# A change to a kernel

A Trainium2 kernel in Tile for eight cores. Each change is traced through the code before it is run; then its result is given, and at the end why.

## The inputs

From the reference program:

~~~python
kernel_name = 'mk_flamingo_gated_d1_seqx_r4_4439c9'
~~~

The reference program's inputs, by name, type and shape, before any split over the cores:

~~~text
x: bfloat16 [4, 512, 512]
ctx_2048: bfloat16 [4, 512, 512]
g_xattn: bfloat16 [1]
g_ffn: bfloat16 [1]
L0_ffn_Wa: bfloat16 [512, 1536]
L0_ffn_Wp: bfloat16 [512, 512]
L0_ffn_w_std: bfloat16 [16]
L0_ffn_w_rec: bfloat16 [16]
~~~

## The kernel

This version passes the check below.

~~~python
import contextlib
import functools
import numpy as np
import ml_dtypes
import concourse.bass as bass
from concourse import mybir
from concourse.libnrt import PhysicalAddress, get_dma_mask_from_physical, logical_to_physical_core_id
ALU = mybir.AluOpType
ACT = mybir.ActivationFunctionType
AX = mybir.AxisListType
BF = mybir.dt.bfloat16
F16 = mybir.dt.float16
F32 = mybir.dt.float32
I32 = mybir.dt.int32
I16 = mybir.dt.int16
POOL = mybir.EngineType.Pool
SP = mybir.EngineType.SP
SUM_LO, SUM_HI = 1e-28, 1e28
RND = float(1.5 * 2**30)
def input_shard_spec():
    return {
        "x": (("core_a", "core_b"), None, None),
        "ctx_2048": (("core_a", "core_b"), "hbm", None),
    }
def _const_table():
    t = np.zeros((128, 512), np.float32)
    p = np.arange(128)
    t[:, 0:128] = np.eye(128)
    t[:, 128:256] = p[:, None] <= p[None, :]
    for h in range(16):
        mine = p // 32 == h % 4
        t[h, 256:384] = mine & (p % 32 < 24)
        t[h, 384:512] = mine & (p % 32 >= 24)
    return t.astype(ml_dtypes.bfloat16)
def _half_table():
    t = np.zeros((2, 16, 10), np.float32)
    for m in range(2):
        for i in range(8):
            t[m, 8 * m + i, i // 4] = 1.0
            t[m, 8 * m + i, 2 + i] = 1.0
    return t.reshape(32, 10).astype(ml_dtypes.bfloat16)
@functools.cache
def _phys(logical, node):
    return logical_to_physical_core_id(logical, node, trn_type="TRN2")
@functools.cache
def _mask(a, b):
    return get_dma_mask_from_physical(a, b)
def _route(arm, r):
    lg = arm.logical
    dst = _phys(lg - lg % 8 + r, arm.node_id_4)
    pa = PhysicalAddress.from_phys(dst)
    m = _mask(arm.pa.phys, dst)
    return dict(pid=pa.pnc, routing_id=pa.rid, dma_engine_mask=m), bin(m).count("1")
def kernel(tc, ins, outs):
    nc = tc.nc
    v, s, g, pe = nc.vector, nc.scalar, nc.gpsimd, nc.tensor
    out = outs[0]
    ctab = nc.inline_tensor(_const_table(), name="ctab")
    htab = nc.inline_tensor(_half_table(), name="htab")
    s.preload_act_table_set("natural_log_exp_and_others")
    h = nc.sync.snap(nc.sync.partition_id() % 2)
    with tc.sbuf_pool(name="sb", bufs=1) as sb, tc.psum_pool(name="ps", bufs=1) as ps:
        def psA(dt=F32, shape=(128, 512)):
            return ps.tile(list(shape), dt, tag="A", bufs=6, name="A")
        def psO(dt, shape):
            return ps.tile(list(shape), dt, tag="O", bufs=2, name="O")
        def T(shape, dt, name):
            return sb.tile(list(shape), dt, name=name)
        wqr = T([128, 2, 4, 256], BF, "wqr")
        xnr = [T([128, 2, 4, 128], BF, f"xnr{a}") for a in range(2)]
        xr = T([128, 2, 2, 256], BF, "xr")
        yr = [T([128, 2, 2, 256], BF, "yrA"), T([128, 2, 2, 128], BF, "yrC"), T([128, 2, 2, 128], BF, "yrD")]
        ev = [T([128, 8, 256], BF, f"ev{t}") for t in range(4)]
        flags = T([1, 8, 32], F32, "flags")
        cb = T([128, 512], BF, "cb")
        hs = T([16, 10], BF, "hs")
        xt = T([128, 2, 512], BF, "xt")
        ct = T([128, 2, 512], BF, "ct")
        wqk = T([128, 4, 2, 192], BF, "wqk")
        wlo = T([128, 4, 2, 64], BF, "wlo")
        wv = T([128, 4, 256], BF, "wv")
        wp = T([128, 4, 256], BF, "wp")
        gg = T([128, 2], BF, "gg")
        wsr = T([16, 2], BF, "wsr")
        c_in = ins["ctx_2048"][0].rearrange("(j p) d -> j p d", p=128)
        x_in = ins["x"][0].rearrange("(a two p) d -> two a p d", two=2, p=128)
        wa_in = ins["L0_ffn_Wa"].rearrange("(k p) c -> p k c", p=128)
        for j in range(2):
            s.dma_start(out=ct[:, j], in_=c_in[j])
        s.dma_start(out=cb[:], in_=ctab[:])
        for a in range(2):
            nc.sync.dma_start(out=xt[:, a], in_=x_in[bass.ds(h, 1), a][0])
        nc.sync.dma_start(out=gg[:, 0:1], in_=ins["g_xattn"][:].unsqueeze(0).to_broadcast([128, 1]))
        nc.sync.dma_start(out=gg[:, 1:2], in_=ins["g_ffn"][:].unsqueeze(0).to_broadcast([128, 1]))
        nc.sync.dma_start(out=wsr[:, 0:1], in_=ins["L0_ffn_w_std"][:].unsqueeze(1))
        nc.sync.dma_start(out=wsr[:, 1:2], in_=ins["L0_ffn_w_rec"][:].unsqueeze(1))
        nc.sync.dma_start(out=hs[:], in_=htab.rearrange("(h p) c -> h p c", h=2)[bass.ds(h, 1)][0])
        for i in range(2):
            nc.sync.dma_start(out=wlo[:, :, i], in_=wa_in[:, :, 1280 + 128 * i:1408 + 128 * i][:, :, bass.ds(h * 64, 64)])
        for i in range(2):
            nc.sync.dma_start(out=wqk[:, :, i], in_=wa_in[:, :, 384 * i:384 * i + 384][:, :, bass.ds(h * 192, 192)])
        nc.sync.dma_start(out=wv[:], in_=wa_in[:, :, 768:1280][:, :, bass.ds(h * 256, 256)])
        ident = cb[:, 0:128]
        cst = T([128, 4], F32, "cst")
        v.memset(cst[:, 1:2], 1e-5)
        VA = T([128, 4, 8, 33], BF, "VA")
        g.memset(VA[:, :, :, 32:33], 1.0)
        tg = T([128, 2], F32, "tg")
        tg1 = T([128, 1], F32, "tg1")
        with tc.collective(
            replica_groups=[list(range(8))], sems=12,
            shared_outs=[wqr[:], flags[:], xr[:], *[t[:] for t in (*xnr, *yr, *ev)]],
        ) as cc:
            def send(parts, engines=(POOL,)):
                for arm in tc.SwitchCoreId(list(engines)):
                    k = arm.logical % 8
                    total = {}
                    for sem, dst, src, r, acq in parts(k & 1, k):
                        kw, inc = _route(arm, r)
                        cc.remote_dma(dst, src, remote_sem=cc.sems[sem], **kw)
                        total.setdefault(sem, [0, acq])[0] += inc
                    for sem, (inc, acq) in total.items():
                        cc.wait_inc(cc.sems[sem], inc, acquire=[acq])
            ms = contextlib.ExitStack()
            ms.enter_context(tc.manual_schedule(engines={mybir.EngineType.DVE, mybir.EngineType.Activation, mybir.EngineType.PE, POOL}))
            am = T([128, 8], BF, "am")
            am1 = T([8, 1], F32, "am1")
            amB = T([8, 128], BF, "amB")
            wq, wdq = (T([128, 4, 2], F32, n) for n in ("wq", "wdq"))
            wh = T([128, 4, 2, 128], F16, "wh")
            wo = T([128, 4, 2, 128], BF, "wo")
            st = T([128, 4, 6], F32, "st")
            mv = T([128, 2, 2], F32, "mv")
            nm = T([128, 2], F32, "nm")
            rs = T([128, 2], F32, "rs")
            xm = T([128, 2, 512], F32, "xm")
            ax, xs, xq, xdq = (T([128, 2, 4], F32, n) for n in ("ax", "xs", "xq", "xdq"))
            xh = T([128, 2, 512], F16, "xh")
            xb = T([128, 2, 512], BF, "xb")
            u16 = T([16, 1], F32, "u16")
            uB = T([16, 128], BF, "uB")
            u8 = T([128, 8], F32, "u8")
            wc = T([16, 2], F32, "wc")
            r16 = T([16, 2, 2], BF, "r16")
            qs = T([128, 2], F32, "qs")
            wh8 = T([128, 4, 2, 8, 32], BF, "wh8")
            df = T([128, 4, 8, 8], F32, "df")
            b4 = lambda ap: ap.rearrange("p (b c) -> p b c", b=4)
            f4 = lambda ap: ap.rearrange("p k j c -> p (k j) c")
            bc = lambda ap: ap.rearrange("p k j -> p (k j)").unsqueeze(2).to_broadcast([128, 4, 128])
            hd = lambda ap: ap.rearrange("p k (h d) -> p k h d", h=8)
            def busy(n):
                scr = psO(F32, (128, 512))
                for _ in range(n):
                    pe.matmul(scr[:], lhsT=ident, rhs=cb[:], start=True, stop=True)
            def rnd(ap):
                w = ap.bitcast(I16)
                v.tensor_scalar(out=w, in0=w, scalar1=RND, scalar2=RND, op0=ALU.add, op1=ALU.subtract)
            def deq_w(eng, e):
                eng.tensor_tensor(out=f4(wo[:, 2 * e:2 * e + 2]), in0=f4(wh[:, 2 * e:2 * e + 2]), in1=bc(wdq[:, 2 * e:2 * e + 2]), op=ALU.mult)
            def deq_x(eng, a):
                eng.tensor_tensor(out=b4(xb[:, a]), in0=b4(xh[:, a]), in1=xdq[:, a].unsqueeze(2).to_broadcast([128, 4, 128]), op=ALU.mult)
            def center(a):
                s.activation(out=xm[:, a], in_=xt[:, a], func=ACT.Identity, bias=nm[:, a:a + 1])
            def rstd(a):
                s.activation(out=rs[:, a:a + 1], in_=mv[:, a, 1:2], func=ACT.Ln, bias=cst[:, 1:2])
                s.activation(out=rs[:, a:a + 1], in_=rs[:, a:a + 1], func=ACT.Exp, scale=-0.5)
            def amax_x(a):
                v.tensor_reduce(out=ax[:, a], in_=b4(xm[:, a]), axis=AX.X, op=ALU.max, apply_absolute_value=True)
            g.tensor_scalar(out=u16[:], in0=wsr[:, 1:2], scalar1=0.1, scalar2=None, op0=ALU.is_gt)
            g.tensor_scalar(out=wc[:], in0=wsr[:], scalar1=1e-8, scalar2=None, op0=ALU.max)
            g.tensor_copy(out=uB[:], in_=u16[:].to_broadcast([16, 128]))
            for i in range(2):
                g.tensor_scalar(out=r16[:, i], in0=hs[:, 0:2], scalar1=wc[:, i:i + 1], scalar2=None, op0=ALU.mult)
            for j in range(2):
                v.tensor_reduce(out=am[:, 4 * j:4 * j + 4], in_=b4(ct[:, j]), axis=AX.X, op=ALU.max, apply_absolute_value=True)
            wT = [psA(BF, (128, 2, 2, 128)) for _ in range(2)]
            for j in range(2):
                for kb in range(4):
                    pe.transpose(wT[kb // 2][:, kb % 2, j], ct[:, j, kb * 128:kb * 128 + 128], ident)
            amT = psA(BF, (8, 128))
            pe.transpose(amT[:], am[:], ident)
            v.bn_stats(out=st[:, 0], in_=xt[:, 0])
            v.tensor_reduce(out=am1[:], in_=amT[:], axis=AX.X, op=ALU.max)
            v.bn_aggr(out=mv[:, 0], in_=st[:, 0])
            v.tensor_copy(out=amB[:], in_=am1[:].to_broadcast([8, 128]))
            v.tensor_scalar(out=nm[:, 0:1], in0=mv[:, 0, 0:1], scalar1=-1.0, scalar2=None, op0=ALU.mult)
            amP = psA(F32, (128, 8))
            pe.matmul(amP[:], lhsT=amB[:], rhs=cb[0:8, 0:8], start=True, stop=True)
            busy(8)
            pu = psO(F32, (128, 8))
            pe.matmul(pu[:], lhsT=uB[:], rhs=hs[:, 2:10], start=True, stop=True)
            psc = psO(F32, (128, 2))
            for i in range(2):
                pe.matmul(psc[:], lhsT=cb[0:16, 256 + 128 * i:384 + 128 * i], rhs=r16[:, i], start=i == 0, stop=i == 1)
            busy(3)
            center(0)
            rstd(0)
            v.bn_stats(out=st[:, 1], in_=xt[:, 1])
            v.tensor_scalar(out=wdq[:].rearrange("p k j -> p j k"), in0=amP[:].rearrange("p (j k) -> p j k", j=2),
                            scalar1=1e-6, scalar2=256.0 / 448.0, op0=ALU.max, op1=ALU.mult)
            v.bn_aggr(out=mv[:, 1], in_=st[:, 1])
            v.reciprocal(out=wq[:], in_=wdq[:])
            v.tensor_scalar(out=nm[:, 1:2], in0=mv[:, 1, 0:1], scalar1=-1.0, scalar2=None, op0=ALU.mult)
            v.tensor_tensor(out=f4(wh[:, 0:2]), in0=f4(wT[0][:]), in1=bc(wq[:, 0:2]), op=ALU.mult)
            for kb in range(2, 4):
                for j in range(2):
                    s.activation(out=wh[:, kb, j], in_=wT[1][:, kb - 2, j], func=ACT.Copy, scale=wq[:, kb, j:j + 1])
            rnd(wh[:, 0:2])
            deq_w(g, 0)
            rnd(wh[:, 2:4])
            s.activation(out=tg[:], in_=gg[:], func=ACT.Exp, scale=2.0)
            for kb in range(2, 4):
                for j in range(2):
                    s.activation(out=wo[:, kb, j], in_=wh[:, kb, j], func=ACT.Copy, scale=wdq[:, kb, j:j + 1])
            s.activation(out=wp[:, 0, 0:1], in_=wdq[:, 0, 0:1], func=ACT.Copy)
            nc.sync.dma_start(out=wp[:], in_=ins["L0_ffn_Wp"].rearrange("(k p) c -> p k c", p=128)[:, :, bass.ds(h * 256, 256)])
            flat = wo[:].rearrange("p k j c -> p (k j c)")
            send(lambda m, k: [(0, wqr[:, m].rearrange("p k c -> p (k c)"), flat, r, wqr[:]) for r in (k ^ 1, k)])
            center(1)
            rstd(1)
            amax_x(0)
            v.tensor_scalar(out=tg[:], in0=tg[:], scalar1=1.0, scalar2=None, op0=ALU.add)
            v.tensor_scalar(out=xs[:, 0], in0=ax[:, 0], scalar1=rs[:, 0:1], scalar2=1e-4, op0=ALU.mult, op1=ALU.max)
            v.reciprocal(out=tg[:], in_=tg[:])
            v.reciprocal(out=xq[:, 0], in_=xs[:, 0])
            v.tensor_scalar(out=tg[:], in0=tg[:], scalar1=-2.0, scalar2=1.0, op0=ALU.mult, op1=ALU.add)
            v.tensor_scalar(out=xq[:, 0], in0=xq[:, 0], scalar1=rs[:, 0:1], scalar2=448.0 / 256.0, op0=ALU.mult, op1=ALU.mult)
            v.tensor_scalar(out=tg1[:], in0=tg[:, 0:1], scalar1=256.0 / 448.0, scalar2=None, op0=ALU.mult)
            v.tensor_tensor(out=b4(xh[:, 0]), in0=b4(xm[:, 0]), in1=xq[:, 0].unsqueeze(2).to_broadcast([128, 4, 128]), op=ALU.mult)
            v.tensor_scalar(out=xdq[:, 0], in0=xs[:, 0], scalar1=tg1[:], scalar2=None, op0=ALU.mult)
            rnd(xh[:, 0])
            deq_x(v, 0)
            amax_x(1)
            v.tensor_scalar(out=xs[:, 1], in0=ax[:, 1], scalar1=rs[:, 1:2], scalar2=1e-4, op0=ALU.mult, op1=ALU.max)
            v.reciprocal(out=xq[:, 1], in_=xs[:, 1])
            v.tensor_scalar(out=xq[:, 1], in0=xq[:, 1], scalar1=rs[:, 1:2], scalar2=448.0 / 256.0, op0=ALU.mult, op1=ALU.mult)
            v.tensor_scalar(out=xdq[:, 1], in0=xs[:, 1], scalar1=tg1[:], scalar2=None, op0=ALU.mult)
            s.activation(out=u8[:], in_=pu[:], func=ACT.Copy)
            s.activation(out=qs[:], in_=psc[:], func=ACT.Copy, scale=float(1 / np.sqrt(32.0)))
            v.tensor_tensor(out=b4(xh[:, 1]), in0=b4(xm[:, 1]), in1=xq[:, 1].unsqueeze(2).to_broadcast([128, 4, 128]), op=ALU.mult)
            ql, kl = hd(wlo[:, :, 0]), hd(wlo[:, :, 1])
            ub = u8[:].unsqueeze(1).unsqueeze(3).to_broadcast([128, 4, 8, 8])
            g.tensor_tensor(out=df[:], in0=kl, in1=ql, op=ALU.subtract)
            g.tensor_copy(out=wh8[:, :, 0, :, 0:24], in_=hd(wqk[:, :, 0]))
            g.tensor_copy(out=wh8[:, :, 1, :, 0:24], in_=hd(wqk[:, :, 1]))
            g.tensor_tensor(out=df[:], in0=df[:], in1=ub, op=ALU.mult)
            for i in (1, 0):
                g.tensor_tensor(out=wh8[:, :, i, :, 24:32], in0=(ql, kl)[i], in1=df[:], op=(ALU.add, ALU.subtract)[i])
            xqT = T([128, 2, 4, 128], BF, "xqT")
            x1 = T([128, 2, 512], BF, "x1")
            xn = T([128, 2, 512], BF, "xn")
            xno = T([128, 2, 4, 128], BF, "xno")
            mv2 = T([128, 2, 2], F32, "mv2")
            rs2 = T([128, 2], F32, "rs2")
            def transposes(src, e):
                pt = psA(BF, (128, 2, 128))
                for kb in range(2):
                    pe.transpose(pt[:, kb], src[:, (2 * e + kb) * 128:(2 * e + kb) * 128 + 128], ident)
                return pt
            p1s = [psA(), psA()]
            def turn1(a):
                pe.matmul(p1s[a][:], lhsT=ident, rhs=xt[:, a], start=True, stop=False)
                for e in range(2):
                    pt = transposes(xb[:, a], e)
                    s.activation(out=xqT[:, a, 2 * e:2 * e + 2], in_=pt[:], func=ACT.Copy)
            def xattn(a):
                for kb in range(4):
                    pe.matmul(p1s[a][:], lhsT=xqT[:, a, kb], rhs=wqr[:, :, kb], start=False, stop=kb == 3)
            def stats2(a):
                v.bn_stats(out=st[:, 2 + a], in_=p1s[a][:])
            def rstd2(a):
                v.bn_aggr(out=mv2[:, a], in_=st[:, 2 + a])
                s.activation(out=rs2[:, a:a + 1], in_=mv2[:, a, 1:2], func=ACT.Ln, bias=cst[:, 1:2])
                s.activation(out=rs2[:, a:a + 1], in_=rs2[:, a:a + 1], func=ACT.Exp, scale=-0.5)
            def norm2(a):
                v.tensor_scalar(out=xn[:, a], in0=p1s[a][:], scalar1=mv2[:, a, 0:1], scalar2=rs2[:, a:a + 1],
                                op0=ALU.subtract, op1=ALU.mult)
            def turn2(a):
                pts = [transposes(xn[:, a], e) for e in range(2)]
                if a == 0:
                    s.activation(out=xno[:, a, 0:2], in_=pts[0][:], func=ACT.Copy)
                else:
                    v.tensor_copy(out=xno[:, a, 0:2], in_=pts[0][:])
                v.tensor_copy(out=xno[:, a, 2:4], in_=pts[1][:])
                fl = lambda ap: ap.rearrange("p k c -> p (k c)")
                send(lambda m, k: [(1 + a, fl(xnr[a][:, m]), fl(xno[:, a]), r, xnr[a][:]) for r in (k ^ 1, k)])
            turn1(0)
            xattn(0)
            busy(4)
            stats2(0)
            rnd(xh[:, 1])
            rstd2(0)
            deq_x(v, 1)
            turn1(1)
            norm2(0)
            turn2(0)
            xattn(1)
            s.activation(out=x1[:, 0], in_=p1s[0][:], func=ACT.Copy)
            busy(1)
            stats2(1)
            rstd2(1)
            KT = T([128, 2, 2, 256], BF, "KT")
            QT = T([128, 2, 2, 256], BF, "QT")
            def proj_qk(a, i, gi, q_act=False):
                pk = psA(F32, (128, 256))
                for kt in range(4):
                    pe.matmul(pk[:], lhsT=wh8[:, kt, i, 4 * gi:4 * gi + 4].rearrange("p h d -> p (h d)"),
                              rhs=xnr[a][:, :, kt], start=kt == 0, stop=kt == 3)
                if i == 1:
                    s.activation(out=KT[:, a, gi], in_=pk[:], func=ACT.Copy)
                elif q_act:
                    s.activation(out=QT[:, a, gi], in_=pk[:], func=ACT.Copy, scale=qs[:, gi:gi + 1])
                else:
                    v.tensor_scalar(out=QT[:, a, gi], in0=pk[:], scalar1=qs[:, gi:gi + 1], scalar2=None, op0=ALU.mult)
            def proj_v(a, j):
                pv = psA(F32, (128, 256))
                for kt in range(4):
                    pe.matmul(pv[:], lhsT=xnr[a][:, j, kt], rhs=wv[:, kt], start=kt == 0, stop=kt == 3)
                v.tensor_scalar(out=VA[:, 2 * a + j, :, 0:32], in0=pv[:].rearrange("p (h d) -> p h d", h=8),
                                scalar1=tg[:, 1:2], scalar2=None, op0=ALU.mult)
            CH = [(0, 1), (2,), (3,)]
            NT = [2, 1, 1]
            yb = [T([128, 2, NT[c], 128], BF, f"yb{c}") for c in range(3)]
            yo = [T([128, NT[c], 2, 128], BF, f"yo{c}") for c in range(3)]
            RL = T([128, 32], F32, "RL")
            rl = [RL[:, a:b].rearrange("p (g t h) -> p g t h", g=2, h=4) for a, b in ((0, 16), (16, 24), (24, 32))]
            def blocks(c):
                col, runs, at = 0, [], {}
                for j in range(CH[c][-1] + 1):
                    t0 = max(j, CH[c][0])
                    runs.append((j, t0, col))
                    for t in range(t0, CH[c][-1] + 1):
                        at[j, t] = col
                        col += 128
                return runs, at, col
            def scores(c, q):
                runs, at, w = blocks(c)
                bank = [psA(), psA()]
                for j, t0, col in runs:
                    n_t = CH[c][-1] + 1 - t0
                    for e in range(2):
                        gi, hh = (2 * q + e) // 4, (2 * q + e) % 4
                        rows = slice(32 * hh, 32 * hh + 32)
                        pe.matmul(bank[e][:, col:col + 128 * n_t], lhsT=KT[rows, j // 2, gi, 128 * (j % 2):128 * (j % 2) + 128],
                                  rhs=QT[rows, t0 // 2, gi, 128 * (t0 % 2):128 * (t0 % 2) + 128 * n_t],
                                  start=True, stop=True, tile_position=(32 * hh, 0))
                Ps = []
                for e in range(2):
                    P = sb.tile([128, 512], BF, tag="P", bufs=24, name="P")
                    s.activation(out=P[:, 0:w], in_=bank[e][:, 0:w], func=ACT.Exp)
                    Ps.append(P)
                return Ps
            def mask(c, P):
                w = blocks(c)[2]
                dg = P[:, 0:w].rearrange("p (b c) -> p b c", c=128)
                dg = dg[:, 0:3:2] if c == 0 else dg[:, w // 128 - 1:w // 128]
                v.tensor_tensor(out=dg, in0=dg, in1=cb[:, 128:256].unsqueeze(1).to_broadcast([128, NT[c], 128]), op=ALU.mult)
            Ob = {}
            def pv(c, n, P):
                gi, hh = n // 4, n % 4
                _, at, _ = blocks(c)
                if hh == 0:
                    Ob[c, gi] = psO(F32, (128, NT[c], 4, 33))
                O = Ob[c, gi]
                for i, t in enumerate(CH[c]):
                    for j in range(t + 1):
                        pe.matmul(O[:, i, hh], lhsT=P[:, at[j, t]:at[j, t] + 128], rhs=VA[:, j, n], start=j == 0, stop=j == t)
                if hh == 3:
                    r = rl[c][:, gi]
                    v.reciprocal(out=r, in_=O[:, :, :, 32])
                    v.tensor_tensor(out=yb[c][:, gi].rearrange("p t (h d) -> p t h d", h=4), in0=O[:, :, :, 0:32],
                                    in1=r.unsqueeze(3).to_broadcast([128, NT[c], 4, 32]), op=ALU.mult)
            def y_out(c, gi):
                py = psO(BF, (128, NT[c], 128))
                for i in range(NT[c]):
                    pe.transpose(py[:, i], yb[c][:, gi, i], ident)
                v.tensor_copy(out=yo[c][:, :, gi], in_=py[:])
            mine = [T([128, 256], BF, f"mine{t}") for t in range(4)]
            def exchange_y(c):
                f = lambda ap: ap.rearrange("p a b -> p (a b)") if NT[c] == 1 else ap.rearrange("p a b -> p (a b)")
                src = yo[c][:].rearrange("p t g c -> p (t g c)")
                send(lambda m, k: [(4 + c, f(yr[c][:, m]), src, r, yr[c][:]) for r in (k ^ 1, k)])
            def project(t):
                c = max(t - 1, 0)
                y = yr[c][:].rearrange("p m a b -> p m (a b)").rearrange("p m (t g c) -> p m t g c", t=NT[c], g=2)
                po = psA(F32, (128, 256))
                for gi in range(4):
                    pe.matmul(po[:], lhsT=y[:, gi // 2, t - CH[c][0], gi % 2], rhs=wp[:, gi], start=gi == 0, stop=gi == 3)
                v.tensor_tensor(out=mine[t][:], in0=po[:], in1=xr[:, t // 2, t % 2], op=ALU.add)
                for arm in tc.SwitchCoreId([POOL, SP]):
                    k = arm.logical % 8
                    kw, _ = _route(arm, 0)
                    cc.remote_dma(ev[t][:, k], mine[t][:], remote_sem=cc.sems[7 + t], **kw)
                    if k == 0:
                        inc = sum(bin(_mask(_phys(arm.logical + r, arm.node_id_4), arm.pa.phys)).count("1") for r in range(8))
                        cc.wait_inc(cc.sems[7 + t], inc, acquire=[ev[t][:]])
                        w = 1 if t < 3 else 2
                        for b in range(0, 4, w):
                            nc.sync.dma_start(out=out[b:b + w, 128 * t:128 * t + 128].rearrange("b p d -> p b d"),
                                              in_=ev[t][:, 2 * b:2 * b + 2 * w].rearrange("p (b m) c -> p b (m c)", m=2))
            def sums_flag():
                ok = T([128, 2, 32], BF, "ok")
                g.tensor_scalar(out=ok[:, 0], in0=RL[:], scalar1=SUM_LO, scalar2=None, op0=ALU.is_ge)
                g.tensor_scalar(out=ok[:, 1], in0=RL[:], scalar1=SUM_HI, scalar2=None, op0=ALU.is_le)
                good = psO(F32, (1, 32))
                for i in range(2):
                    pe.matmul(good[:], lhsT=VA[:, 0, 0, 32:33], rhs=ok[:, i], start=i == 0, stop=i == 1)
                fl = T([1, 32], F32, "fl")
                s.activation(out=fl[:], in_=good[:], func=ACT.Copy)
                inc = cc.remote_dma_broadcast_einops(flags[:], fl[:], remote_sem=cc.sems[11], repeat="R p f -> S p R f")
                cc.wait_inc(cc.sems[11], inc, acquire=[flags[:]])
            def recompute_if_unsafe():
                worst = T([1, 1], I32, "worst")
                v.tensor_reduce(out=worst[:], in_=flags[:].rearrange("p r f -> p (r f)"), axis=AX.X, op=ALU.min)
                n_ok = nc.values_load(worst[0:1, 0:1], min_val=0, max_val=256,
                                      skip_runtime_bounds_check_because="it is a count of at most 256 by construction")
                with tc.If(n_ok < 256):
                    exact_softmax()
            def exact_softmax():
                keep = T([128, 2, 128], F32, "keep")
                kp = psA(BF, (128, 128))
                pe.transpose(kp[:], cb[:, 128:256], ident)
                v.tensor_copy(out=keep[:, 0], in_=kp[:])
                v.tensor_scalar(out=keep[:, 1], in0=kp[:], scalar1=1.0, scalar2=3e38, op0=ALU.subtract, op1=ALU.mult)
                wpf = T([128, 4, 512], BF, "wpf")
                nc.sync.dma_start(out=wpf[:], in_=ins["L0_ffn_Wp"].rearrange("(k p) c -> p k c", p=128))
                yt = T([128, 4, 256], BF, "yt")
                mine_all = T([128, 4, 512], BF, "mine_all")
                every = T([128, 8, 2048], BF, "every")
                QK = T([128, 8, 2, 512], BF, "QK")
                own = T([128, 4], F32, "own")
                for i in range(4):
                    v.tensor_reduce(out=own[:, i:i + 1], in_=ident[:, 32 * i:32 * i + 32], axis=AX.X, op=ALU.max)
                halves = lambda ap: ap.rearrange("p (a c) -> p a c", a=2)
                for n in range(8):
                    v.tensor_scalar(out=halves(QK[:, n, 0]), in0=QT[:, :, n // 4], scalar1=own[:, n % 4:n % 4 + 1], scalar2=None, op0=ALU.mult)
                    v.tensor_copy(out=halves(QK[:, n, 1]), in_=KT[:, :, n // 4])
                qk = T([128, 2, 512], BF, "qk")
                vh = T([128, 4, 33], BF, "vh")
                yh = T([128, 4, 32], BF, "yh")
                Sm = T([128, 512], F32, "Sm")
                mx = T([128, 2], F32, "mx")
                Pt = T([128, 512], BF, "Pt")
                PT = T([128, 4, 128], BF, "PT")
                with tc.For_i(0, 8) as n:
                    v.tensor_copy(out=qk[:].rearrange("p i c -> p (i c)"), in_=QK[:].rearrange("p n i c -> p n (i c)")[:, bass.ds(n, 1)][:, 0])
                    v.tensor_copy(out=vh[:], in_=VA[:, :, bass.ds(n, 1)][:, :, 0])
                    for t in range(4):
                        w = 128 * t + 128
                        S = psA()
                        pe.matmul(S[:, 0:w], lhsT=qk[:, 0, 128 * t:w], rhs=qk[:, 1, 0:w], start=True, stop=True)
                        if t > 0:
                            v.tensor_copy(out=Sm[:, 0:128 * t], in_=S[:, 0:128 * t])
                        v.tensor_tensor(out=Sm[:, 128 * t:w], in0=S[:, 128 * t:w], in1=keep[:, 0], op=ALU.mult)
                        v.tensor_tensor(out=Sm[:, 128 * t:w], in0=Sm[:, 128 * t:w], in1=keep[:, 1], op=ALU.add)
                        v.tensor_reduce(out=mx[:, 0:1], in_=Sm[:, 0:w], axis=AX.X, op=ALU.max)
                        v.tensor_scalar(out=mx[:, 0:1], in0=mx[:, 0:1], scalar1=-1.0, scalar2=None, op0=ALU.mult)
                        s.activation(out=Pt[:, 0:w], in_=Sm[:, 0:w], func=ACT.Exp, bias=mx[:, 0:1])
                        tr = psA(BF, (128, 4, 128))
                        for j in range(t + 1):
                            pe.transpose(tr[:, j], Pt[:, 128 * j:128 * j + 128], ident)
                        v.tensor_copy(out=PT[:, 0:t + 1], in_=tr[:, 0:t + 1])
                        O = psO(F32, (128, 33))
                        for j in range(t + 1):
                            pe.matmul(O[:], lhsT=PT[:, j], rhs=vh[:, j], start=j == 0, stop=j == t)
                        v.reciprocal(out=mx[:, 1:2], in_=O[:, 32:33])
                        v.tensor_scalar(out=yh[:, t], in0=O[:, 0:32], scalar1=mx[:, 1:2], scalar2=None, op0=ALU.mult)
                    v.tensor_copy(out=yt[:].rearrange("p t (n d) -> p t n d", n=8)[:, :, bass.ds(n, 1)][:, :, 0], in_=yh[:])
                for gi in range(2):
                    py = psA(BF, (128, 4, 128))
                    for t in range(4):
                        pe.transpose(py[:, t], yt[:, t, 128 * gi:128 * gi + 128], ident)
                    v.tensor_copy(out=mine_all[:, gi], in_=py[:].rearrange("p t c -> p (t c)"))
                v.tensor_copy(out=mine_all[:, 2:4], in_=x1[:])
                with tc.collective(replica_groups=[list(range(8))], shared_outs=[every[:]], sems=1) as c2:
                    inc = c2.remote_dma_broadcast_einops(every[:], mine_all[:].rearrange("p a b -> p (a b)"),
                                                         remote_sem=c2.sems[0], repeat="R p f -> S p R f")
                    c2.wait_inc(c2.sems[0], inc, acquire=[every[:]])
                eb = T([128, 2, 4, 512], BF, "eb")
                o = T([128, 4, 512], BF, "o")
                with tc.For_i(0, 4) as b:
                    v.tensor_copy(out=eb[:].rearrange("p m a c -> p (m a c)"),
                                  in_=every[:].rearrange("p (b m) f -> p b (m f)", m=2)[:, bass.ds(b, 1)][:, 0])
                    for t in range(4):
                        po = psA()
                        for gi in range(4):
                            pe.matmul(po[:], lhsT=eb[:, gi // 2, gi % 2, 128 * t:128 * t + 128], rhs=wpf[:, gi],
                                      start=gi == 0, stop=gi == 3)
                        v.tensor_tensor(out=o[:, t], in0=po[:], in1=eb[:, t % 2, 2 + t // 2], op=ALU.add)
                    nc.sync.dma_start(out=out[bass.ds(b, 1)][0].rearrange("(t p) d -> p t d", p=128), in_=o[:])
            steps = [(c, q) for c in range(3) for q in range(4)]
            live = {}
            def S(k):
                live[k] = scores(*steps[k])
            def M(k):
                for P in live[k]:
                    mask(steps[k][0], P)
            def PV(k):
                c, q = steps[k]
                for e, P in enumerate(live.pop(k)):
                    pv(c, 2 * q + e, P)
            proj_qk(0, 1, 0)
            proj_qk(0, 0, 0, q_act=True)
            norm2(1)
            proj_qk(0, 1, 1)
            S(0)
            turn2(1)
            S(1)
            proj_qk(0, 0, 1)
            M(0)
            S(2)
            M(1)
            S(3)
            s.activation(out=x1[:, 1], in_=p1s[1][:], func=ACT.Copy)
            send(lambda m, k: [(3, xr[:, a, m], x1[:, a, 256 * (r & 1):256 * (r & 1) + 256], r, xr[:])
                               for a in range(2) for r in (k ^ 1, k)])
            proj_qk(1, 1, 0)
            proj_qk(1, 0, 0)
            proj_v(0, 0)
            S(4)
            M(2)
            proj_v(0, 1)
            PV(0)
            S(5)
            M(3)
            PV(1)
            proj_qk(1, 1, 1)
            proj_qk(1, 0, 1)
            PV(2)
            S(6)
            proj_v(1, 0)
            M(4)
            PV(3)
            S(7)
            M(5)
            y_out(0, 0)
            y_out(0, 1)
            exchange_y(0)
            PV(4)
            S(8)
            M(6)
            proj_v(1, 1)
            PV(5)
            S(9)
            M(7)
            PV(6)
            y_out(1, 0)
            S(10)
            M(8)
            PV(7)
            project(0)
            y_out(1, 1)
            exchange_y(1)
            S(11)
            M(9)
            PV(8)
            project(1)
            PV(9)
            M(10)
            PV(10)
            y_out(2, 0)
            M(11)
            PV(11)
            y_out(2, 1)
            exchange_y(2)
            project(2)
            project(3)
            sums_flag()
            ms.close()
        recompute_if_unsafe()
~~~

## The check

Each version is built for the chip and then run in the instruction-level simulator with its race detector on. The run must end, and the outputs must be finite and agree with the reference within bounds. A version can fail by a data race, a semaphore race, a deadlock, NaN or inf, wrong values, a read of memory that it has not written, or a refusal by the build. The simulator fills memory that was never written with NaN and refuses most reads of bytes that still belong to an earlier tile. Tile gives a tile its slot at its first write; tiles of one tag take their slots in the order in which the code first writes them, while other ready work may be reordered; a deadlock over slots is found when the kernel is built.

## Change 1, to the kernel above

~~~diff
--- before.py
+++ after.py
@@ -276,13 +276,14 @@
             def norm2(a):
                 v.tensor_scalar(out=xn[:, a], in0=p1s[a][:], scalar1=mv2[:, a, 0:1], scalar2=rs2[:, a:a + 1],
                                 op0=ALU.subtract, op1=ALU.mult)
+            pts = {}
             def turn2(a):
-                pts = [transposes(xn[:, a], e) for e in range(2)]
-                if a == 0:
-                    s.activation(out=xno[:, a, 0:2], in_=pts[0][:], func=ACT.Copy)
-                else:
-                    v.tensor_copy(out=xno[:, a, 0:2], in_=pts[0][:])
-                v.tensor_copy(out=xno[:, a, 2:4], in_=pts[1][:])
+                for e in range(2):
+                    pts[a, e] = transposes(xn[:, a], e)
+            def evac2(eng, a, e):
+                dst, src = xno[:, a, 2 * e:2 * e + 2], pts[a, e][:]
+                s.activation(out=dst, in_=src, func=ACT.Copy) if eng == "ACT" else v.tensor_copy(out=dst, in_=src)
+            def exchange_xn(a):
                 fl = lambda ap: ap.rearrange("p k c -> p (k c)")
                 send(lambda m, k: [(1 + a, fl(xnr[a][:, m]), fl(xno[:, a]), r, xnr[a][:]) for r in (k ^ 1, k)])
             turn1(0)
@@ -295,6 +296,9 @@
             turn1(1)
             norm2(0)
             turn2(0)
+            evac2("ACT", 0, 0)
+            evac2("DVE", 0, 1)
+            exchange_xn(0)
             xattn(1)
             s.activation(out=x1[:, 0], in_=p1s[0][:], func=ACT.Copy)
             busy(1)
@@ -302,23 +306,31 @@
             rstd2(1)
             KT = T([128, 2, 2, 256], BF, "KT")
             QT = T([128, 2, 2, 256], BF, "QT")
-            def proj_qk(a, i, gi, q_act=False):
-                pk = psA(F32, (128, 256))
+            bank = {}
+            def proj_qk(a, i, gi):
+                bank["qk", a, i, gi] = pk = psA(F32, (128, 256))
                 for kt in range(4):
                     pe.matmul(pk[:], lhsT=wh8[:, kt, i, 4 * gi:4 * gi + 4].rearrange("p h d -> p (h d)"),
                               rhs=xnr[a][:, :, kt], start=kt == 0, stop=kt == 3)
+            def evac_qk(eng, a, i, gi):
+                pk = bank.pop(("qk", a, i, gi))
                 if i == 1:
-                    s.activation(out=KT[:, a, gi], in_=pk[:], func=ACT.Copy)
-                elif q_act:
-                    s.activation(out=QT[:, a, gi], in_=pk[:], func=ACT.Copy, scale=qs[:, gi:gi + 1])
+                    dst = KT[:, a, gi]
+                    s.activation(out=dst, in_=pk[:], func=ACT.Copy) if eng == "ACT" else v.tensor_copy(out=dst, in_=pk[:])
                 else:
-                    v.tensor_scalar(out=QT[:, a, gi], in0=pk[:], scalar1=qs[:, gi:gi + 1], scalar2=None, op0=ALU.mult)
+                    scaled(eng, QT[:, a, gi], pk[:], qs[:, gi:gi + 1])
+            def scaled(eng, dst, src, by):
+                if eng == "ACT":
+                    s.activation(out=dst, in_=src, func=ACT.Copy, scale=by)
+                else:
+                    v.tensor_scalar(out=dst, in0=src, scalar1=by, scalar2=None, op0=ALU.mult)
             def proj_v(a, j):
-                pv = psA(F32, (128, 256))
+                bank["v", a, j] = pv = psA(F32, (128, 256))
                 for kt in range(4):
                     pe.matmul(pv[:], lhsT=xnr[a][:, j, kt], rhs=wv[:, kt], start=kt == 0, stop=kt == 3)
-                v.tensor_scalar(out=VA[:, 2 * a + j, :, 0:32], in0=pv[:].rearrange("p (h d) -> p h d", h=8),
-                                scalar1=tg[:, 1:2], scalar2=None, op0=ALU.mult)
+            def evac_v(eng, a, j):
+                pv = bank.pop(("v", a, j))
+                scaled(eng, VA[:, 2 * a + j, :, 0:32], pv[:].rearrange("p (h d) -> p h d", h=8), tg[:, 1:2])
             CH = [(0, 1), (2,), (3,)]
             NT = [2, 1, 1]
             yb = [T([128, 2, NT[c], 128], BF, f"yb{c}") for c in range(3)]
@@ -334,48 +346,53 @@
                         at[j, t] = col
                         col += 128
                 return runs, at, col
-            def scores(c, q):
+            steps = [(c, q) for c in range(3) for q in range(4)]
+            probs = {}
+            def scores(k):
+                c, q = steps[k]
                 runs, at, w = blocks(c)
-                bank = [psA(), psA()]
+                bank["s", k] = two = [psA(), psA()]
                 for j, t0, col in runs:
                     n_t = CH[c][-1] + 1 - t0
                     for e in range(2):
                         gi, hh = (2 * q + e) // 4, (2 * q + e) % 4
                         rows = slice(32 * hh, 32 * hh + 32)
-                        pe.matmul(bank[e][:, col:col + 128 * n_t], lhsT=KT[rows, j // 2, gi, 128 * (j % 2):128 * (j % 2) + 128],
+                        pe.matmul(two[e][:, col:col + 128 * n_t], lhsT=KT[rows, j // 2, gi, 128 * (j % 2):128 * (j % 2) + 128],
                                   rhs=QT[rows, t0 // 2, gi, 128 * (t0 % 2):128 * (t0 % 2) + 128 * n_t],
                                   start=True, stop=True, tile_position=(32 * hh, 0))
-                Ps = []
-                for e in range(2):
-                    P = sb.tile([128, 512], BF, tag="P", bufs=24, name="P")
-                    s.activation(out=P[:, 0:w], in_=bank[e][:, 0:w], func=ACT.Exp)
-                    Ps.append(P)
-                return Ps
-            def mask(c, P):
+            def expo(k, e):
+                w = blocks(steps[k][0])[2]
+                probs[k, e] = P = sb.tile([128, 512], BF, tag="P", bufs=24, name="P")
+                s.activation(out=P[:, 0:w], in_=bank["s", k][e][:, 0:w], func=ACT.Exp)
+            def mask(k, e):
+                c, P = steps[k][0], probs[k, e]
                 w = blocks(c)[2]
                 dg = P[:, 0:w].rearrange("p (b c) -> p b c", c=128)
                 dg = dg[:, 0:3:2] if c == 0 else dg[:, w // 128 - 1:w // 128]
                 v.tensor_tensor(out=dg, in0=dg, in1=cb[:, 128:256].unsqueeze(1).to_broadcast([128, NT[c], 128]), op=ALU.mult)
-            Ob = {}
-            def pv(c, n, P):
+            def pv(k, e):
+                c, q = steps[k]
+                n, P = 2 * q + e, probs.pop((k, e))
                 gi, hh = n // 4, n % 4
-                _, at, _ = blocks(c)
-                if hh == 0:
-                    Ob[c, gi] = psO(F32, (128, NT[c], 4, 33))
-                O = Ob[c, gi]
+                at = blocks(c)[1]
+                if ("o", c, gi) not in bank:
+                    bank["o", c, gi] = psO(F32, (128, NT[c], 4, 33))
+                O = bank["o", c, gi]
                 for i, t in enumerate(CH[c]):
                     for j in range(t + 1):
                         pe.matmul(O[:, i, hh], lhsT=P[:, at[j, t]:at[j, t] + 128], rhs=VA[:, j, n], start=j == 0, stop=j == t)
-                if hh == 3:
-                    r = rl[c][:, gi]
-                    v.reciprocal(out=r, in_=O[:, :, :, 32])
-                    v.tensor_tensor(out=yb[c][:, gi].rearrange("p t (h d) -> p t h d", h=4), in0=O[:, :, :, 0:32],
-                                    in1=r.unsqueeze(3).to_broadcast([128, NT[c], 4, 32]), op=ALU.mult)
-            def y_out(c, gi):
-                py = psO(BF, (128, NT[c], 128))
+            def inverse(c, gi):
+                v.reciprocal(out=rl[c][:, gi], in_=bank["o", c, gi][:, :, :, 32])
+            def normalize(c, gi):
+                v.tensor_tensor(out=yb[c][:, gi].rearrange("p t (h d) -> p t h d", h=4), in0=bank["o", c, gi][:, :, :, 0:32],
+                                in1=rl[c][:, gi].unsqueeze(3).to_broadcast([128, NT[c], 4, 32]), op=ALU.mult)
+            def turn_y(c, gi):
+                bank["y", c, gi] = py = psO(BF, (128, NT[c], 128))
                 for i in range(NT[c]):
                     pe.transpose(py[:, i], yb[c][:, gi, i], ident)
-                v.tensor_copy(out=yo[c][:, :, gi], in_=py[:])
+            def y_out(eng, c, gi):
+                src = bank["y", c, gi][:]
+                s.activation(out=yo[c][:, :, gi], in_=src, func=ACT.Copy) if eng == "ACT" else v.tensor_copy(out=yo[c][:, :, gi], in_=src)
             mine = [T([128, 256], BF, f"mine{t}") for t in range(4)]
             def exchange_y(c):
                 f = lambda ap: ap.rearrange("p a b -> p (a b)") if NT[c] == 1 else ap.rearrange("p a b -> p (a b)")
@@ -384,10 +401,12 @@
             def project(t):
                 c = max(t - 1, 0)
                 y = yr[c][:].rearrange("p m a b -> p m (a b)").rearrange("p m (t g c) -> p m t g c", t=NT[c], g=2)
-                po = psA(F32, (128, 256))
+                bank["po", t] = po = psA(F32, (128, 256))
                 for gi in range(4):
                     pe.matmul(po[:], lhsT=y[:, gi // 2, t - CH[c][0], gi % 2], rhs=wp[:, gi], start=gi == 0, stop=gi == 3)
-                v.tensor_tensor(out=mine[t][:], in0=po[:], in1=xr[:, t // 2, t % 2], op=ALU.add)
+            def residual(t):
+                v.tensor_tensor(out=mine[t][:], in0=bank.pop(("po", t))[:], in1=xr[:, t // 2, t % 2], op=ALU.add)
+            def gather(t):
                 for arm in tc.SwitchCoreId([POOL, SP]):
                     k = arm.logical % 8
                     kw, _ = _route(arm, 0)
@@ -489,83 +508,163 @@
                                       start=gi == 0, stop=gi == 3)
                         v.tensor_tensor(out=o[:, t], in0=po[:], in1=eb[:, t % 2, 2 + t // 2], op=ALU.add)
                     nc.sync.dma_start(out=out[bass.ds(b, 1)][0].rearrange("(t p) d -> p t d", p=128), in_=o[:])
-            steps = [(c, q) for c in range(3) for q in range(4)]
-            live = {}
-            def S(k):
-                live[k] = scores(*steps[k])
-            def M(k):
-                for P in live[k]:
-                    mask(steps[k][0], P)
-            def PV(k):
-                c, q = steps[k]
-                for e, P in enumerate(live.pop(k)):
-                    pv(c, 2 * q + e, P)
+            def exchange_x1():
+                send(lambda m, k: [(3, xr[:, a, m], x1[:, a, 256 * (r & 1):256 * (r & 1) + 256], r, xr[:])
+                                   for a in range(2) for r in (k ^ 1, k)])
+            norm2(1)
+            proj_qk(0, 0, 1)
+            proj_qk(0, 0, 0)
+            s.activation(out=x1[:, 1], in_=p1s[1][:], func=ACT.Copy)
             proj_qk(0, 1, 0)
-            proj_qk(0, 0, 0, q_act=True)
-            norm2(1)
+            evac_qk("ACT", 0, 0, 0)
             proj_qk(0, 1, 1)
-            S(0)
+            exchange_x1()
+            evac_qk("DVE", 0, 0, 1)
+            evac_qk("ACT", 0, 1, 0)
             turn2(1)
-            S(1)
-            proj_qk(0, 0, 1)
-            M(0)
-            S(2)
-            M(1)
-            S(3)
-            s.activation(out=x1[:, 1], in_=p1s[1][:], func=ACT.Copy)
-            send(lambda m, k: [(3, xr[:, a, m], x1[:, a, 256 * (r & 1):256 * (r & 1) + 256], r, xr[:])
-                               for a in range(2) for r in (k ^ 1, k)])
+            evac_qk("DVE", 0, 1, 1)
+            scores(1)
+            evac2("ACT", 1, 0)
+            evac2("DVE", 1, 1)
+            proj_v(0, 0)
+            expo(1, 0)
+            exchange_xn(1)
+            scores(2)
+            expo(1, 1)
+            mask(1, 0)
+            scores(0)
+            evac_v("DVE", 0, 0)
+            expo(2, 0)
+            proj_v(0, 1)
+            mask(1, 1)
+            expo(0, 1)
+            mask(2, 0)
+            scores(3)
+            expo(0, 0)
+            proj_qk(1, 1, 1)
+            mask(0, 1)
+            expo(3, 0)
+            mask(0, 0)
+            proj_qk(1, 0, 0)
+            expo(2, 1)
+            evac_qk("DVE", 1, 1, 1)
+            evac_v("ACT", 0, 1)
             proj_qk(1, 1, 0)
-            proj_qk(1, 0, 0)
-            proj_v(0, 0)
-            S(4)
-            M(2)
-            proj_v(0, 1)
-            PV(0)
-            S(5)
-            M(3)
-            PV(1)
-            proj_qk(1, 1, 1)
+            mask(3, 0)
+            mask(2, 1)
+            expo(3, 1)
+            pv(2, 0)
+            pv(2, 1)
+            evac_qk("ACT", 1, 0, 0)
+            pv(3, 0)
+            pv(0, 0)
+            mask(3, 1)
+            pv(0, 1)
+            pv(1, 1)
+            evac_qk("ACT", 1, 1, 0)
+            pv(1, 0)
+            pv(3, 1)
+            proj_v(1, 0)
+            inverse(0, 0)
+            inverse(0, 1)
+            normalize(0, 0)
+            scores(4)
+            normalize(0, 1)
+            scores(9)
+            evac_v("DVE", 1, 0)
+            expo(4, 0)
+            turn_y(0, 1)
+            expo(4, 1)
+            turn_y(0, 0)
+            mask(4, 0)
+            scores(8)
+            y_out("DVE", 0, 1)
+            expo(9, 1)
+            y_out("DVE", 0, 0)
             proj_qk(1, 0, 1)
-            PV(2)
-            S(6)
-            proj_v(1, 0)
-            M(4)
-            PV(3)
-            S(7)
-            M(5)
-            y_out(0, 0)
-            y_out(0, 1)
+            mask(4, 1)
             exchange_y(0)
-            PV(4)
-            S(8)
-            M(6)
+            expo(9, 0)
+            mask(9, 1)
+            pv(4, 0)
+            scores(5)
+            evac_qk("DVE", 1, 0, 1)
+            expo(8, 1)
+            pv(4, 1)
             proj_v(1, 1)
-            PV(5)
-            S(9)
-            M(7)
-            PV(6)
-            y_out(1, 0)
-            S(10)
-            M(8)
-            PV(7)
+            mask(9, 0)
+            expo(5, 0)
+            mask(8, 1)
+            scores(6)
+            expo(5, 1)
+            mask(5, 0)
+            project(1)
+            evac_v("ACT", 1, 1)
+            mask(5, 1)
+            expo(6, 1)
+            scores(7)
+            residual(1)
+            expo(6, 0)
+            pv(5, 0)
             project(0)
-            y_out(1, 1)
+            mask(6, 1)
+            expo(7, 1)
+            gather(1)
+            mask(6, 0)
+            expo(8, 0)
+            pv(6, 0)
+            mask(7, 1)
+            pv(6, 1)
+            pv(5, 1)
+            residual(0)
+            scores(11)
+            expo(7, 0)
+            inverse(1, 0)
+            mask(8, 0)
+            pv(7, 1)
+            gather(0)
+            normalize(1, 0)
+            scores(10)
+            expo(11, 0)
+            mask(7, 0)
+            turn_y(1, 0)
+            pv(7, 0)
+            expo(11, 1)
+            y_out("DVE", 1, 0)
+            mask(11, 0)
+            pv(8, 0)
+            inverse(1, 1)
+            pv(8, 1)
+            expo(10, 0)
+            normalize(1, 1)
+            pv(9, 0)
+            pv(9, 1)
+            mask(11, 1)
+            turn_y(1, 1)
+            expo(10, 1)
+            inverse(2, 0)
+            mask(10, 0)
+            normalize(2, 0)
+            y_out("DVE", 1, 1)
+            pv(10, 0)
+            mask(10, 1)
+            pv(11, 1)
             exchange_y(1)
-            S(11)
-            M(9)
-            PV(8)
-            project(1)
-            PV(9)
-            M(10)
-            PV(10)
-            y_out(2, 0)
-            M(11)
-            PV(11)
-            y_out(2, 1)
+            pv(11, 0)
+            pv(10, 1)
+            turn_y(2, 0)
+            inverse(2, 1)
+            y_out("ACT", 2, 0)
+            normalize(2, 1)
+            turn_y(2, 1)
+            project(2)
+            y_out("DVE", 2, 1)
             exchange_y(2)
-            project(2)
+            residual(2)
+            gather(2)
             project(3)
+            residual(3)
+            gather(3)
             sums_flag()
             ms.close()
         recompute_if_unsafe()
~~~

### Trace

1. Hunks in order.
 - `turn2` splits into transposes, `evac2` and `exchange_xn`; tag A, `xno`, sems 1 and 2.
 - `proj_qk` and `proj_v` split from `evac_qk` and `evac_v`, with the engine chosen per call; tag A, `KT`, `QT`, `VA`.
 - `scores`, `expo`, `mask` and `pv` are keyed by step `k` and head `e`; tags A, P, O.
 - The end of `pv` becomes `inverse` and `normalize`; `y_out` becomes `turn_y` and `y_out`; tag O.
 - `project` splits into `project`, `residual`, `gather`; sems 7 to 10.
 - The main sequence is reordered, with `exchange_x1` (sem 3) ahead of `exchange_xn(1)` (sem 2).

2. Names. `bank`, `pts`, `probs`, `steps` are set before the first call that uses them. `scaled` is defined after `evac_qk` but before it is called. In `proj_v` and `evac_v`, `pv` is a local name and does not replace the function. No inner function assigns `bank` as a local. Every `bank.pop` key ("qk", "v", "po") is made once and popped once.

3. New operands. `VA` may now be written by ScalarE with `scale=by`, where `by` is `tg[:, 1:2]`, a [128,1] fp32 operand like `qs`. `KT` may be written by `v.tensor_copy` from fp32 PSUM, and `yo[2]` by ScalarE from bf16 PSUM. The Trainium skill's PSUM page lets VectorE and ScalarE read PSUM in any dtype; all these destinations are SBUF. GpSimd receives no PSUM operand. `inverse` gives [128, NT, 4] on both sides.

4. Tag A, six slots: does an allocation ever need a release that stands later in the program? Number the tiles from the new sequence.
 - Start: `p1s[1]` live. `proj_qk(0,0,1)` is a1 and `proj_qk(0,0,0)` a2: 3 live. The `x1[:, 1]` copy frees `p1s[1]`. a3, then a2 freed, a4: 3 live. a1 and a3 are freed; `turn2(1)` takes a5, a6: 3 live; a4 freed.
 - `scores(1)` a7, a8: 4. Both `evac2` calls free a5, a6. `proj_v(0,0)` a9; `expo(1,0)` frees a7; `scores(2)` a10, a11: 4. `expo(1,1)` frees a8; `scores(0)` a12, a13: 5.
 - `evac_v` frees a9, `expo(2,0)` a10; `proj_v(0,1)` a14; `expo(0,1)` frees a13; `scores(3)` a15, a16: live 11, 12, 14, 15, 16, so 5. a12 freed; a17: 5. a15 freed; a18: 5. a11, a17, a14 freed; a19: 3. a16, a18, a19 are freed before `proj_v(1,0)`.

5. Middle and end of tag A. a20 (`proj_v(1,0)`), `scores(4)` 21 and 22, `scores(9)` 23 and 24: 5 live. 20, 21, 22 freed; `scores(8)` 25 and 26: 4. 24 freed; `proj_qk(1,0,1)` 27: 4. 23 freed; `scores(5)` 28 and 29: 5. 27 and 26 freed; `proj_v(1,1)` 30: 4. 28 freed; `scores(6)` 31 and 32: 5. 29 freed; `project(1)` 33: 5. 30 and 32 freed; `scores(7)` 34 and 35: 5. 33 and 31 freed; `project(0)` 36: 4. 35, 25, 36 freed; `scores(11)`: 3. 34 freed; `scores(10)`: 4. The peak is 5 of 6, and every release precedes the allocation in the text.

6. Tag O, two slots. `pv(2,0)` opens o(0,1); `pv(0,0)` opens o(0,0): full. Both `normalize` calls precede `turn_y(0,1)` and `turn_y(0,0)`: full again. Both `y_out` calls precede `pv(4,0)`, which opens o(1,0); `pv(6,0)` opens o(1,1): full. Does `turn_y(1,0)` find a slot? `normalize(1,0)` stands before it and frees o(1,0). `y_out("DVE", 1, 0)` precedes `pv(8,0)`, which opens o(2,0). `normalize(1,1)` precedes `turn_y(1,1)`. `normalize(2,0)` and `y_out("DVE", 1, 1)` precede `pv(10,0)`. y(2,0) sits beside o(2,1); `y_out("ACT", 2, 0)` and `normalize(2,1)` precede `turn_y(2,1)`. Slots suffice throughout.

7. Complete sums before `inverse`? (0,0) needs steps 0 and 1: `pv(0,0)`, `pv(0,1)`, `pv(1,1)`, `pv(1,0)` all stand before it. (0,1) needs steps 2 and 3, the last being `pv(3,1)`, also before. (1,0): `pv(5,1)` is the last and precedes it. (1,1): `pv(7,0)` precedes it. (2,0): `pv(9,1)` precedes it. (2,1): `pv(10,1)` precedes it. Complete in all six cases.

8. Accumulation within an O bank. A `start` clears the bits of a whole bank, by the Trainium skill's PSUM page. Could shuffled heads clear a half-made sum? Each `O[:, i, hh]` runs its j loop from start to stop without another group in that bank; finished data stays. The shuffle of heads is harmless.

9. Exponent, mask, value order. k=3: `mask(3,0)` before `pv(3,0)`, `mask(3,1)` before `pv(3,1)`. k=7: `mask(7,1)`, `expo(7,0)`, `pv(7,1)`, `mask(7,0)`, `pv(7,0)`. k=10: `mask(10,0)`, `pv(10,0)`, `mask(10,1)`, later `pv(10,1)`. k=11: both masks before either `pv`. The remaining eight steps mask both heads first. P has 24 tiles for 24 buffers, so no slot is reused.

10. Sources of scores and values. `scores(1)` and `scores(0)` use gi 0, a=0, evacuated before. `scores(2)` needs KT and QT (0, gi 1); both DVE evacuations precede it. `scores(4)`, `(9)`, `(8)`, `(5)` need gi 0, a=1: `evac_qk("ACT", 1, 0, 0)` and `("ACT", 1, 1, 0)` precede. `scores(6)` needs QT (1, gi 1): `evac_qk("DVE", 1, 0, 1)` precedes. `pv(4,0)` needs VA block 2, from `evac_v("DVE", 1, 0)`; `pv(8,0)` needs block 3, from `evac_v("ACT", 1, 1)`. All are written first.

11. Row tiles: do two heads with different `tile_position` share a bank? `two[e]` gives each head its own tile, and one tile sees only one row position. Closed by `two[e]`.

12. Exchanges. `exchange_x1` follows both x1 copies. `proj_qk(1,1,1)` follows `exchange_xn(1)`; `project(1)` follows `exchange_y(0)`. `gather(1)` runs before `gather(0)` on all cores; sems 8 and 7 are separate. Can core 0, held in the wait of `gather(1)`, starve a sender? Senders need only `exchange_y(0)`, which core 0 has already sent. No cycle appears, and each semaphore keeps one total and one wait.

13. Weighing: no fault found. The riskiest access is `turn_y(1,0)` taking an O slot while o(1,1) is still open, closed by `normalize(1, 0)` ahead of it. In the new sequence all dependencies and slot releases run forward in the written order, so a topological order exists. The forecast is a pass.

Verdict before the run: it passes the check (chance of passing: 88 in 100).

### Result

The version passed the check.

## Why change 1 passed

A near version deadlocked:

~~~text
concourse.bass_interp.DeadlockException: Deadlock detected!
Tile O_10204 (needed by I-10205, InstMatmult from kernel.py::392) is waiting for a slot of tag 'O' (without tag= or offset=, a tile's tag is its name) of pool 'ps' (bufs=2); all of that tag's slots are held by O_10196, O_7708.
If the tiles on a line above must be live at the same time, raise bufs= for their tag or give some of them another tag.
Core 0, ins I-10209, InstMatmult from kernel.py::360 deadlocked waiting for instruction I-10205, InstMatmult from kernel.py::392 to start in instruction I-10209
[cut]
~~~

From that version to this one:

~~~diff
--- before.py
+++ after.py
@@ -514,154 +514,154 @@
             norm2(1)
             proj_qk(0, 0, 1)
+            proj_qk(0, 0, 0)
+            s.activation(out=x1[:, 1], in_=p1s[1][:], func=ACT.Copy)
             proj_qk(0, 1, 0)
-            evac_qk("ACT", 0, 0, 1)
+            evac_qk("ACT", 0, 0, 0)
             proj_qk(0, 1, 1)
-            s.activation(out=x1[:, 1], in_=p1s[1][:], func=ACT.Copy)
-            proj_qk(0, 0, 0)
-            evac_qk("DVE", 0, 1, 0)
-            evac_qk("ACT", 0, 1, 1)
             exchange_x1()
+            evac_qk("DVE", 0, 0, 1)
+            evac_qk("ACT", 0, 1, 0)
             turn2(1)
-            evac_qk("DVE", 0, 0, 0)
+            evac_qk("DVE", 0, 1, 1)
+            scores(1)
+            evac2("ACT", 1, 0)
+            evac2("DVE", 1, 1)
+            proj_v(0, 0)
+            expo(1, 0)
+            exchange_xn(1)
             scores(2)
-            evac2("ACT", 1, 1)
-            evac2("DVE", 1, 0)
-            proj_v(0, 0)
+            expo(1, 1)
+            mask(1, 0)
+            scores(0)
+            evac_v("DVE", 0, 0)
+            expo(2, 0)
+            proj_v(0, 1)
+            mask(1, 1)
+            expo(0, 1)
+            mask(2, 0)
+            scores(3)
+            expo(0, 0)
+            proj_qk(1, 1, 1)
+            mask(0, 1)
+            expo(3, 0)
+            mask(0, 0)
+            proj_qk(1, 0, 0)
             expo(2, 1)
-            exchange_xn(1)
-            scores(1)
-            expo(2, 0)
+            evac_qk("DVE", 1, 1, 1)
+            evac_v("ACT", 0, 1)
+            proj_qk(1, 1, 0)
+            mask(3, 0)
             mask(2, 1)
-            proj_v(0, 1)
-            evac_v("DVE", 0, 0)
-            expo(1, 1)
-            mask(2, 0)
-            scores(0)
-            expo(1, 0)
-            mask(1, 1)
-            scores(3)
-            evac_v("DVE", 0, 1)
-            expo(0, 0)
-            proj_qk(1, 0, 0)
-            mask(1, 0)
             expo(3, 1)
-            mask(0, 0)
+            pv(2, 0)
+            pv(2, 1)
+            evac_qk("ACT", 1, 0, 0)
+            pv(3, 0)
+            pv(0, 0)
+            mask(3, 1)
+            pv(0, 1)
             pv(1, 1)
-            pv(2, 1)
-            expo(3, 0)
-            proj_qk(1, 1, 1)
-            evac_qk("DVE", 1, 0, 0)
-            expo(0, 1)
-            mask(3, 1)
-            pv(0, 0)
-            mask(3, 0)
+            evac_qk("ACT", 1, 1, 0)
+            pv(1, 0)
+            pv(3, 1)
+            proj_v(1, 0)
+            inverse(0, 0)
+            inverse(0, 1)
+            normalize(0, 0)
+            scores(4)
+            normalize(0, 1)
+            scores(9)
+            evac_v("DVE", 1, 0)
+            expo(4, 0)
+            turn_y(0, 1)
+            expo(4, 1)
+            turn_y(0, 0)
+            mask(4, 0)
+            scores(8)
+            y_out("DVE", 0, 1)
+            expo(9, 1)
+            y_out("DVE", 0, 0)
             proj_qk(1, 0, 1)
-            evac_qk("ACT", 1, 1, 1)
-            mask(0, 1)
-            pv(3, 1)
-            pv(0, 1)
-            pv(3, 0)
-            evac_qk("ACT", 1, 0, 1)
-            pv(2, 0)
-            pv(1, 0)
-            proj_v(1, 0)
-            inverse(0, 1)
-            inverse(0, 0)
-            normalize(0, 1)
-            scores(6)
-            normalize(0, 0)
-            turn_y(0, 1)
-            evac_v("DVE", 1, 0)
-            scores(10)
-            expo(6, 0)
-            y_out("DVE", 0, 1)
-            expo(6, 1)
-            turn_y(0, 0)
-            mask(6, 0)
-            scores(7)
-            expo(10, 0)
-            y_out("DVE", 0, 0)
-            pv(6, 0)
-            mask(6, 1)
-            proj_v(1, 1)
+            mask(4, 1)
             exchange_y(0)
-            expo(7, 1)
-            mask(10, 0)
-            pv(6, 1)
-            expo(7, 0)
-            scores(11)
-            evac_v("DVE", 1, 1)
-            expo(10, 1)
-            proj_qk(1, 1, 0)
-            mask(7, 1)
-            mask(7, 0)
-            expo(11, 0)
-            project(1)
-            mask(10, 1)
-            evac_qk("DVE", 1, 1, 0)
-            expo(11, 1)
-            mask(11, 0)
-            pv(10, 1)
-            scores(5)
-            residual(1)
-            scores(4)
-            mask(11, 1)
-            expo(5, 1)
-            gather(1)
-            pv(10, 0)
-            pv(11, 1)
-            expo(4, 1)
-            pv(11, 0)
-            pv(7, 0)
-            mask(5, 1)
-            scores(9)
-            inverse(2, 1)
-            expo(4, 0)
-            normalize(2, 1)
-            project(0)
-            mask(4, 1)
-            expo(5, 0)
-            mask(4, 0)
-            expo(9, 1)
-            pv(4, 1)
-            mask(5, 0)
-            pv(7, 1)
-            turn_y(2, 1)
-            residual(0)
-            scores(8)
             expo(9, 0)
             mask(9, 1)
+            pv(4, 0)
+            scores(5)
+            evac_qk("DVE", 1, 0, 1)
+            expo(8, 1)
+            pv(4, 1)
+            proj_v(1, 1)
+            mask(9, 0)
+            expo(5, 0)
+            mask(8, 1)
+            scores(6)
+            expo(5, 1)
+            mask(5, 0)
+            project(1)
+            evac_v("ACT", 1, 1)
+            mask(5, 1)
+            expo(6, 1)
+            scores(7)
+            residual(1)
+            expo(6, 0)
+            pv(5, 0)
+            project(0)
+            mask(6, 1)
+            expo(7, 1)
+            gather(1)
+            mask(6, 0)
+            expo(8, 0)
+            pv(6, 0)
+            mask(7, 1)
+            pv(6, 1)
+            pv(5, 1)
+            residual(0)
+            scores(11)
+            expo(7, 0)
+            inverse(1, 0)
+            mask(8, 0)
+            pv(7, 1)
+            gather(0)
+            normalize(1, 0)
+            scores(10)
+            expo(11, 0)
+            mask(7, 0)
+            turn_y(1, 0)
+            pv(7, 0)
+            expo(11, 1)
+            y_out("DVE", 1, 0)
+            mask(11, 0)
+            pv(8, 0)
+            inverse(1, 1)
+            pv(8, 1)
+            expo(10, 0)
+            normalize(1, 1)
+            pv(9, 0)
+            pv(9, 1)
+            mask(11, 1)
+            turn_y(1, 1)
+            expo(10, 1)
+            inverse(2, 0)
+            mask(10, 0)
+            normalize(2, 0)
+            y_out("DVE", 1, 1)
+            pv(10, 0)
+            mask(10, 1)
+            pv(11, 1)
+            exchange_y(1)
+            pv(11, 0)
+            pv(10, 1)
+            turn_y(2, 0)
+            inverse(2, 1)
+            y_out("ACT", 2, 0)
+            normalize(2, 1)
+            turn_y(2, 1)
+            project(2)
             y_out("DVE", 2, 1)
-            gather(0)
-            pv(5, 0)
-            pv(5, 1)
-            inverse(1, 1)
-            pv(9, 1)
-            expo(8, 0)
-            normalize(1, 1)
-            pv(4, 0)
-            mask(9, 0)
-            inverse(1, 0)
-            turn_y(1, 1)
-            expo(8, 1)
-            pv(9, 0)
-            normalize(1, 0)
-            mask(8, 0)
-            turn_y(1, 0)
-            y_out("ACT", 1, 1)
-            mask(8, 1)
-            y_out("DVE", 1, 0)
-            pv(8, 0)
-            pv(8, 1)
-            exchange_y(1)
-            inverse(2, 0)
-            normalize(2, 0)
-            turn_y(2, 0)
-            y_out("DVE", 2, 0)
-            project(2)
             exchange_y(2)
             residual(2)
+            gather(2)
             project(3)
-            gather(2)
             residual(3)
             gather(3)
~~~

The rule, stated under the check, is that tiles of tag O get their slots in the order of their first writes; the message shows `bufs=2`. A first write must therefore not stand ahead of the work that frees its slot, if that work waits for that write or is queued behind it or behind something that waits for it.

The near version breaks this at `turn_y(2, 1)`. There `pv(6, 0)` opens o(1,1) and `pv(4, 1)` opens o(1,0) after `normalize(2, 1)`. `turn_y(2, 1)` then needs a third slot, while `inverse(1, 1)` and `normalize(1, 1)` come later on VectorE, behind `y_out("DVE", 2, 1)`, which waits for that transpose. The remaining `pv(5, 0)`, `pv(5, 1)` and `pv(4, 0)` for o(1,0) also stand behind it on TensorE.

The message fits. The transpose in `turn_y` needs O_10204; by the printed order the only O tiles open there are o(1,0) (O_10196) and o(1,1) (O_7708), which the message gives by number only. Counting instructions from O_10196 through `pv(4, 1)`, `mask(5, 0)` and `pv(7, 1)` reaches exactly O_10204. The blocked I-10209 is then the first matmul of `scores(8)`.

In the passing version `normalize(1, 0)` precedes `turn_y(1, 0)`, `normalize(1, 1)` precedes `turn_y(1, 1)`, and `normalize(2, 1)` precedes `turn_y(2, 1)`. In the reordered sequence at most two O tiles are open at any point. Tag A peaks at five of six.

On a chip. No chip run of this version is shown, and a pass in the simulator leaves that open.

The trace in hindsight. The forecast was right. Step 6 decided it: it replays the two O slots and finds each release written before the next opening, the property the near version lacks. Recounting steps 4 and 5 gives the same tag A peak, five of six.

Step 12 is false in "held in the wait of `gather(1)`": here `cc.wait_inc` executes nothing and itself holds no engine; core 0's reads of `ev[1]` wait. It is false again in "Senders need only `exchange_y(0)`": `residual(1)` also reads `xr`, from `exchange_x1`, sent earlier by every core. The conclusion of no cycle stands.

The pass settles the slot and order questions of steps 4 to 7 and 9 to 10 for the simulator. No step rests on left-out lines.

To carry over. When a change reorders a hand-scheduled kernel whose PSUM tag has few slots, replay each tag in order of first writes and check that the lines freeing a slot stand ahead of the tile that takes it, or at least do not wait for it or behind it, on every engine queue involved.
